# Vision transformer block: patch embedding, attention, mixture-of-experts feed-forward layer

A Trainium2 kernel in raw Bass, and a series of changes to it. Each change is traced through the code, then its result is given.

The kernel embeds 592 tokens from pixel chunks, normalises them, applies twelve-head attention and ends with a shared and gated-expert feed-forward layer. Most matmul operands are split into a high and a low fp16 part, so that the PE sums products of the parts in the PSUM tensor `PS`, whose eight banks are reused from stage to stage. ACT makes most high parts by copies, many of them scaled, DVE makes most low parts by `scalar_tensor_tensor` subtractions and does the statistics, GpSimd takes some low parts and gates, and the sync queue issues most of the loads and the stores. Each engine runs its own stream inside one block, and named semaphores, counted up by `then_inc` and read by `wait_ge`, order every exchange between streams.

## The inputs

The reference program's inputs, by name, type and shape:

~~~text
x: float32 [16, 3, 96, 96]
cls_tok: float32 [1, 1, 192]
L0_tok_ln_gamma: float32 [3840]
L0_tok_ln_beta: float32 [3840]
L0_tok_W: float32 [3840, 192]
L0_tok_b: float32 [192]
L0_attn_w_q: float32 [192, 192]
L0_attn_b_q: float32 [192]
L0_attn_w_k: float32 [192, 192]
L0_attn_b_k: float32 [192]
L0_attn_w_v: float32 [192, 192]
L0_attn_b_v: float32 [192]
L0_attn_w_o: float32 [192, 192]
L0_attn_b_o: float32 [192]
L0_attn_bias_table: float32 [257, 12]
L0_ffn_router_w: float32 [192, 8]
L0_ffn_w_gate: float32 [8, 192, 192]
L0_ffn_w_up: float32 [8, 192, 192]
L0_ffn_w_down: float32 [8, 192, 192]
L0_ffn_ws_gate: float32 [192, 768]
L0_ffn_ws_up: float32 [192, 768]
L0_ffn_ws_down: float32 [768, 192]
L0_ffn_sg_w: float32 [192, 1]
L0_ffn_sg_b: float32 [1]
~~~

## The kernel

This version passes the check below. Parts that the changes do not touch are left out, as marked.

~~~python
from contextlib import ExitStack
import concourse.bass as bass
from concourse import mybir
F32 = mybir.dt.float32
F16 = mybir.dt.float16
ALU = mybir.AluOpType
ACT = mybir.ActivationFunctionType
AX = mybir.AxisListType
P = 128
IMAGES, POSITIONS, D = 16, 37, 192
N = IMAGES * POSITIONS
HALF = N // 2
TILES = 5
NPAD = TILES * P
REST = N - 4 * P
PATCH_DIM = 16 * 16 * 15
EPS = 1e-5
INNER, RING, RK = 6, 2, 96
CHUNKS = INNER + RING
SHIFTS = 5
HEADS, HD = 12, 16
GROUPS, LANES = 3, 4
BLOCK = GROUPS * POSITIONS
QROWS = 64 + POSITIONS
PAIRS = IMAGES // 2
VW = GROUPS * HD + GROUPS
QC, KC, VC, OC, RC = 0, 384, 768, 960, 1152
AW = RC + 9
CROWS = 97
EXPERTS, HID, SHARED = 8, 192, 768
FT = (SHARED + EXPERTS * HID) // P
ST = SHARED // P
PIECES = 3
PT_ = FT // PIECES
SX, SW, SPIX, SPW, SK, SQ, SP_, SV, SCTX, SH = 64.0, 64.0, 16.0, 256.0, 16.0, 4.0, 256.0, 16.0, 16.0, 16.0
XW = SX * SW
GATE_STEP = 6
CONSTS = 128 + 2 * CHUNKS + 1 + D + GROUPS + EXPERTS
FRONT = 3 * P
NORMS = ((0, range(0, 5), 5), (10, range(0, 3), 10), (10, range(3, 5), 15), (20, range(0, 5), 20))
def f_expert(f):
    pair, k = divmod(f - ST, 3)
    return (2 * pair, 2 * pair + 1) if k == 1 else (2 * pair + k // 2, 2 * pair + k // 2)
def kq_product(f):
    half, r = divmod(f, 6)
    return r // GROUPS, r % GROUPS, half
def two_experts(f):
    return f >= ST and (f - ST) % 3 == 1
def vit_kernel(nc, x_inner, x_ring, w_inner, w_ring, gb, consts, j_rev, ind, tok_b, cls, tab,
               aw_a, aw_b, aw_c, f_a, f_b, f_d, gate_rows, out):
    with ExitStack() as ctx:
        def sb(name, shape, dt=F32):
            return ctx.enter_context(nc.sbuf_tensor(name, shape, dt))
        def sem(name):
            return ctx.enter_context(nc.semaphore(name))
        PS = ctx.enter_context(nc.psum_tensor("PS", [P, 8, 512], F32))
# ... lines 57 to 85 left out
        WHC = CHUNKS * (D + 1) // 2
# ... lines 87 to 101 left out
        XC = sb("XC", [CROWS, NPAD], F16)
# ... lines 103 to 106 left out
        WC = sb("WC", [CROWS, AW], F16)
        KFC = 2 * LANES * 4 * BLOCK
# ... lines 109 to 116 left out
        SCOLS = 2 * BLOCK
# ... lines 118 to 128 left out
        PC = PT_ * P
        stage = sb("stage", [P, 4 * PC + PT_ * D])
        piece0 = sb("piece0", [P, 3 * PC + PT_ * D])
        def stages(p):
            r = (stage, stage, xhl)[p]
            ab = r[:, 0:4 * PC].rearrange("p (k g c) -> p k g c", k=2, g=2)
            return ab[:, 0], ab[:, 1], r[:, 4 * PC:4 * PC + PT_ * D].rearrange("p (f d) -> p f d", f=PT_)
        def split(p):
            r = (piece0, slab, xsq)[p]
            up = r[:, 0:3 * PC].bitcast(F16).rearrange("p (k g c) -> p k g c", k=3, g=2)
            dn = r[:, 3 * PC:3 * PC + PT_ * D].bitcast(F16).rearrange("p (k f d) -> p k f d", k=2, f=PT_)
            return up[:, 0], up[:, 1], up[:, 2], dn[:, 0], dn[:, 1]
# ... lines 141 to 144 left out
        GT = sb("GT", [EXPERTS, NPAD])
        work = vhl[:, 0:7 * HALF].rearrange("p (k n) -> p k n", k=7)
        silu, sgate, hf = work[:, 0:2], work[:, 2:4], work[:, 4:7]
        ABUF = 3
# ... lines 149 to 156 left out
        d_gb, d_cst, d_rows, d_tab, d_aw = sem("d_gb"), sem("d_cst"), sem("d_rows"), sem("d_tab"), sem("d_aw")
        d_f = [sem(f"d_f{i}") for i in range(PIECES)]
        d_g = [sem(f"d_g{e}") for e in range(EXPERTS)]
        d_gt, d_out = sem("d_gt"), sem("d_out")
        names = """p_sq p_st p_bw p_main p_bias p_t p_k p_q p_v p_s p_pt p_av p_ct p_wo p_r p_gt p_gu p_dn p_end
                   a_first a_xh a_xsq a_s0 a_ring a_bw a_sqr a_cs a_aw a_wh a_sqrt a_hi a_kh a_q1 a_vh a_exp a_pth a_chi a_e a_dup a_sig a_gt
                   a_fw a_silu a_ah
                   v_one v_ind v_pad v_aw0 v_jm v_jr v_xl v_fold v_wl v_awl v_mk v_stat v_h v_hn v_lo  v_kk v_q2 v_vm v_xr v_sg v_max v_sub
                   v_ptl v_cn v_rd v_clo v_lg v_gate v_gx v_fw v_hf v_acc v_fin v_al v_bn
                   g_pad g_vl g_sg g_al g_dup""".split()
        S = {n: sem(n) for n in names}
        def bank(b, rows=P):
            return PS[0:rows, b, :]
        def xparts(cols, kc=CROWS):
            return [XAh[:, cols], XAh[:, cols], XB[:, cols], XAl[:, cols], XC[0:kc, cols]]
        def cparts(cols):
            return [CAh[:, cols], CAh[:, cols], CB[:, cols], CAl[:, cols], CC[:, cols]]
        def wparts(c0, c1):
            return [WAh[:, c0:c1], WAl[:, c0:c1], WB[:, c0:c1], WAh[:, c0:c1], WC[:, c0:c1]]
        def pair_cols(C, p, rows):
            c0 = 2 * p * POSITIONS
            return C[0:rows, c0:c0 + 2 * POSITIONS].rearrange("p (b q) -> p b q", b=2)
        def pair_queries(b, pr, k, rows):
            c0 = (2 * pr + k) * QROWS
            return PS[0:rows, b, c0:c0 + 2 * 64].rearrange("p (b q) -> p b q", b=2)[:, :, 0:POSITIONS]
        block = ctx.enter_context(nc.Block())
        @block.sync
        def _(sp):
            def load_pixels(i):
                rows, src = (P, x_inner[:, 2 * i:2 * i + 2, :]) if i < 3 else (RK, x_ring)
                sp.dma_start(xsv[0:rows, 2 * i:2 * i + 2, :], src).then_inc(d_x[i], 16)
            def load_weights(i):
                if i < 3:
                    sp.dma_start(slabv[:, :, 2 * i:2 * i + 2, :],
                                 w_inner[:, :, 2 * i:2 * i + 2, :].rearrange("s p c d -> p s c d")).then_inc(d_w[i], 16)
                else:
                    sp.dma_start(wring[0:RK, :, :], w_ring).then_inc(d_w[i], 16)
            sp.dma_start(gbs[:, :, :], gb).then_inc(d_gb, 16)
            for i in range(4):
                load_weights(i)
                load_pixels(i)
            sp.wait_ge(S["v_aw0"], 1)
            sp.dma_start(awst[:, 0, :], aw_a).then_inc(d_aw, 16)
            sp.dma_start(awst[:, 1, :], aw_b).then_inc(d_aw, 16)
            sp.dma_start(awst[0:64, 2, :], aw_c[0:64, :]).then_inc(d_aw, 16)
            for r0 in (64, 96):
                sp.dma_start(awst[r0:r0 + 1, 2, :], aw_c[r0:r0 + 1, :]).then_inc(d_aw, 16)
            for p in range(PIECES):
                if p == 1:
                    sp.wait_ge(S["a_fw"], 6)
                    sp.wait_ge(S["v_fw"], 6)
                if p == 2:
                    sp.wait_ge(S["p_av"], PAIRS)
                cols = slice(p * PC, (p + 1) * PC)
                sa, sbb, sd = stages(p)
                sp.dma_start(sa, f_a[:, :, cols]).then_inc(d_f[p], 16)
                sp.dma_start(sbb, f_b[:, :, cols]).then_inc(d_f[p], 16)
                sp.dma_start(sd, f_d[:, p * PT_:(p + 1) * PT_, :]).then_inc(d_f[p], 16)
            sp.wait_ge(S["a_gt"], 2)
            sp.dma_start(gate_rows[:, :], GT[:, 0:N]).then_inc(d_gt, 16)
            sp.wait_ge(d_gt, 16)
            for e in range(EXPERTS):
                sp.dma_start(Gb[:, e, :], gate_rows[e:e + 1, :].to_broadcast([P, N])).then_inc(d_g[e], 16)
            for t0, t1_ in ((0, 2), (2, 4)):
                sp.wait_ge(S["v_fin"], t1_)
                sp.dma_start(out[t0 * P:t1_ * P, :].rearrange("(t p) d -> p t d", p=P),
                             fin[:, t0:t1_, 0:D]).then_inc(d_out, 16)
            sp.wait_ge(S["v_fin"], TILES)
            sp.dma_start(out[4 * P:N, :], fin[0:REST, 4, 0:D]).then_inc(d_out, 16)
            sp.wait_ge(d_out, 48)
        @block.tensor
        def _(pe):
# ... lines 229 to 242 left out
            def square_rows(i):
# ... lines 244 to 246 left out
                K = P if i < 3 else RK
# ... lines 248 to 254 left out
            def patches(i):
                if i == 0:
                    pe.wait_ge(S["a_cs"], 1)
                K = P if i < 3 else RK
                pe.wait_ge(S["a_xh"], i + 1)
                pe.wait_ge(S["v_xl"], i + 1)
                pe.wait_ge(S["a_wh"], i + 1)
                pe.wait_ge(S["v_wl"], i + 1)
                for j in (2 * i, 2 * i + 1):
                    for n, w in enumerate((wh, wl)):
                        mm(PS[:, 0, 0:D], oneh[0:K, :].to_broadcast([K, P]), w[0:K, j, 0:D],
                           start=(j == 0 and n == 0), stop=(j == CHUNKS - 1 and n == 1), skip_group_check=True)
                    for t in range(TILES):
                        tok = slice(t * P, (t + 1) * P)
                        o = PS[:, 3 + t // 2, 256 * (t % 2):256 * (t % 2) + D + 1]
                        mm(o, xh[0:K, j, tok], wh[0:K, j, :], start=(j == 0 and t % 2 == 0), stop=False,
                           skip_group_check=True)
                        mm(o, xl[0:K, j, tok], wh[0:K, j, :], start=False, stop=False, skip_group_check=True)
                        last = mm(o[:, 0:D], xh[0:K, j, tok], wl[0:K, j, :], start=False, stop=(j == CHUNKS - 1),
                                  skip_group_check=True)
                if i == 3:
                    last.then_inc(S["p_main"], 1)
            for i in range(4):
                beta_rows(i)
                square_rows(i)
                patches(i)
            pe.wait_ge(S["a_sqr"], 1)
            for t in range(TILES):
                last = mm(PS[:, 1, t:t + 1], sqrows[:, t * P:(t + 1) * P], one[:, :], start=(t == 0), stop=True,
                          skip_group_check=True)
            last.then_inc(S["p_st"], 1)
            pe.wait_ge(S["a_bw"], 3)
            pe.wait_ge(d_rows, 80)
            for t in range(TILES):
                tok = slice(t * P, (t + 1) * P)
                mm(PS[:, (6, 6, 7, 7, 2)[t], D * (t % 2):D * (t % 2) + D], inds[:, tok], biasrow[:, :],
                   start=(t % 2 == 0), stop=True, skip_group_check=True).then_inc(S["p_bias"], 1)
            def transposes(n, banks, tiles):
                for t in tiles:
                    pe.wait_ge(S["v_hn"], TILES * n + t + 1)
                    oa = PS[:, banks[0], t * P:(t + 1) * P] if t < 3 else PS[:, banks[2], (t - 3) * P:(t - 2) * P]
                    ob = PS[:, banks[1], t * P:(t + 1) * P] if t < 3 else PS[:, banks[2], (t - 1) * P:t * P]
                    nc.tensor.transpose(oa, hn[:, t, 0:P], ident)
                    pe.wait_ge(S["a_dup"], TILES * n + t + 1)
                    nc.tensor.transpose(ob, hn[:, t, P:2 * P], ident).then_inc(S["p_t"], 1)
            transposes(0, (1, 2, 0), range(3))
            def tokens_ready(n, half, k):
                if k in (0, 2):
                    pe.wait_ge(S["a_hi"], 4 * n + 2 * half + (1 if k == 0 else 2))
                if k in (3, 4):
                    pe.wait_ge(S["v_lo"], 4 * n + 2 * half + (1 if k == 3 else 2))
            pe.wait_ge(S["a_aw"], 3)
            pe.wait_ge(S["v_awl"], 3)
            for f in range(12):
                q, g, half = kq_product(f)
                if f == 3:
                    transposes(0, (1, 2, 0), (3, 4))
                c0 = (QC if q else KC) + g * P
                if f >= 4:
                    q4, g4, half4 = kq_product(f - 4)
                    pe.wait_ge(S["v_q2" if q4 else "v_kk"], GROUPS * half4 + g4 + 1)
                cols = slice(half * HALF, (half + 1) * HALF)
                for i, (w, x) in enumerate(zip(wparts(c0, c0 + P), xparts(cols))):
                    if f in (0, 6):
                        tokens_ready(0, half, i)
                    last = mm(PS[:, 3 + f % 4, 0:HALF], w, x, start=(i == 0), stop=(i == 4))
                last.then_inc(S["p_q" if q else "p_k"], 1)
            def values(i):
                pe.wait_ge(S["v_awl"], 6)
                pe.wait_ge(S["v_xr"], 4 if i < 4 else 8)
                if i >= 4:
                    pe.wait_ge(S["v_vm"], i - 3)
                for b in (0, 1):
                    xr = [x[:, (2 * i + b) * BLOCK:(2 * i + b + 1) * BLOCK] for x in (RAh, RAh, RB, RAl, RC_)]
                    for k, (w, x) in enumerate(zip(wparts(VC, VC + D), xr)):
                        last = mm(PS[0:BLOCK, (7, 0, 1, 2)[i % 4], b * D:(b + 1) * D], x, w,
                                  start=(k == 0 and b == 0), stop=(k == 4), skip_group_check=True)
                last.then_inc(S["p_v"], 1)
# ... lines 333 to 361 left out
            def av(p):
                pe.wait_ge(S["a_pth"], p + 1)
                pe.wait_ge(S["v_ptl"], p + 1)
                pe.wait_ge(S["g_vl"], p + 1)
                if p in (2, 4):
                    pe.wait_ge(S["v_cn"], p)
# ... lines 368 to 378 left out
            def ct(p):
                pe.wait_ge(S["v_cn"], p + 1)
                pe.wait_ge(S["g_dup"], p + 1)
                if p in (2, 4):
                    pe.wait_ge(S["v_clo"], p)
# ... lines 384 to 390 left out
            def wo(t):
                need = min(2 * (t + 1), PAIRS)
                pe.wait_ge(S["v_clo"], need)
                tok = slice(t * P, (t + 1) * P)
                for k, (x, w) in enumerate(zip(cparts(tok), wparts(OC, OC + D))):
                    last = mm(PS[:, (3, 3, 4, 4, 5)[t], D * (t % 2):D * (t % 2) + D], x, w,
                              start=(k == 0 and t % 2 == 0), stop=(k == 4), skip_group_check=True)
                last.then_inc(S["p_wo"], 1)
# ... lines 399 to 464 left out
            def gates(k):
                if k == 0:
                    pe.wait_ge(S["v_gx"], 1)
                else:
                    pe.wait_ge(S["a_gt"], 1)
                for t in (range(4) if k == 0 else (4,)):
                    last = nc.tensor.transpose(PS[0:EXPERTS, 7, t % 4 * P:(t % 4 + 1) * P], Gf[:, t, :], ident)
                last.then_inc(S["p_gt"], 1)
            def down(f):
                pe.wait_ge(S["a_ah"], 2 * f + 2)
                pe.wait_ge(S["g_al"], min(2 * f + 2, 2 * FT - 1))
                if f == FT - 1:
                    pe.wait_ge(S["v_al"], 1)
# ... lines 478 to 500 left out
        def _(act):
            A = nc.scalar.activation
            def squares(i):
                act.wait_ge(d_x[i], 16)
                K = P if i < 3 else RK
                for j in (2 * i, 2 * i + 1):
                    A(xsqv[0:K, j, 0:N], xsv[0:K, j, :], ACT.Square,
                      scale=cntroot[0:K, j:j + 1]).then_inc(S["a_xsq"], 1)
            def pixels(i):
                act.wait_ge(d_x[i], 16)
                K = P if i < 3 else RK
                A(xh[0:K, 2 * i:2 * i + 2, 0:N], xsv[0:K, 2 * i:2 * i + 2, :], ACT.Copy,
                  scale=SPIX).then_inc(S["a_xh"], 1)
# ... lines 514 to 516 left out
            act.wait_ge(S["v_ind"], 1)
            nc.scalar.dma_start(inds[31:P:32, :], ind[0:1, :].to_broadcast([4, NPAD])).then_inc(d_rows, 16)
            nc.scalar.dma_start(inds[0:1, :], ind[0:1, :]).then_inc(d_rows, 16)
            nc.scalar.dma_start(inds[32:33, :], ind[1:2, :]).then_inc(d_rows, 16)
            for r0 in (0, 64):
                nc.scalar.dma_start(tabs[r0:r0 + 36, :, :], tab[0:36]).then_inc(d_tab, 16)
# ... lines 523 to 525 left out
            act.wait_ge(S["v_one"], 1)
            A(small[:, 47, 0:1], one[:, :], ACT.Square).then_inc(S["a_first"], 1)
            act.wait_ge(d_cst, 16)
            A(wh[:, :, D:D + 1].rearrange("p c o -> p (c o)"), cnt, ACT.Copy).then_inc(S["a_cs"], 1)
            act.wait_ge(d_gb, 16)
            def first_shift(i):
# ... lines 532 to 539 left out
            def weights_high(i):
                K = P if i < 3 else RK
                if i < 3:
                    act.wait_ge(S["v_fold"], 2 * (SHIFTS - 1) * (i + 1))
                else:
                    act.wait_ge(S["a_ring"], RING)
                A(wh[0:K, 2 * i:2 * i + 2, 0:D], we[0:K, 2 * i:2 * i + 2, :], ACT.Copy, scale=SPW).then_inc(S["a_wh"], 1)
            first_shift(0)
            pixels(0)
# ... lines 549 to 561 left out
            squares(3)
            act.wait_ge(S["p_bw"], 1)
            A(biasrow[:, :], PS[:, 2, 0:D], ACT.Copy).then_inc(S["a_bw"], 1)
            act.wait_ge(d_rows, 80)
            act.wait_ge(S["a_bw"], 1)
            A(biasrow[0:1, :], tokb[0:1, :], ACT.Copy).then_inc(S["a_bw"], 1)
            A(biasrow[32:33, :], tokb[32:33, :], ACT.Copy).then_inc(S["a_bw"], 1)
            act.wait_ge(S["p_sq"], 1)
            A(sqrows[:, 0:N].rearrange("p (a n) -> p a n", a=2), PS[:, 6:8, 0:HALF], ACT.Copy).then_inc(S["a_sqr"], 1)
            act.wait_ge(d_aw, 80)
            A(WAh[:, :], awst[:, 0, :], ACT.Copy, scale=SW).then_inc(S["a_aw"], 1)
            A(WB[:, :], awst[:, 1, :], ACT.Copy, scale=SW).then_inc(S["a_aw"], 1)
            A(WC[:, :], awst[0:CROWS, 2, :], ACT.Copy, scale=SW).then_inc(S["a_aw"], 1)
            act.wait_ge(S["p_main"], 1)
            A(csum[:, :], PS[:, 0, 0:D], ACT.Copy).then_inc(S["a_cs"], 1)
            def ffn_high(p, q):
                if q == 0:
                    act.wait_ge(d_f[p], 48)
                Ah, _, Bw, Dh, _ = split(p)
                k, m = divmod(q, 2)
                W, st = (Ah, Bw, Dh)[k], stages(p)[k]
                part = slice(3 * m, 3 * m + 3) if k == 2 else slice(m, m + 1)
                A(W[:, part], st[:, part], ACT.Copy, scale=SW).then_inc(S["a_fw"], 1)
            def root(k):
                row, tiles, ready = NORMS[k]
                act.wait_ge(S["v_stat"], ready)
                A(small[:, row + 1, tiles[0]:tiles[-1] + 1], small[:, row, tiles[0]:tiles[-1] + 1],
                  ACT.Sqrt).then_inc(S["a_sqrt"], 1)
            def high_parts(n, banks, part):
# ... lines 591 to 594 left out
                if n == 1 and part == 0:
                    act.wait_ge(S["p_v"], PAIRS)
                A(XAh[:, cols], a, ACT.Copy, scale=SX).then_inc(S["a_hi"], 1)
                A(XB[:, cols], b, ACT.Copy, scale=SX).then_inc(S["a_hi"], 1)
            def copies(n, tiles):
                for t in tiles:
                    act.wait_ge(S["v_hn"], TILES * n + t + 1)
                    A(hn[:, t, D:256], hn[:, t, P:D], ACT.Copy).then_inc(S["a_dup"], 1)
            def kq_high(f):
                q, g, half = kq_product(f)
                cols = slice(half * HALF, (half + 1) * HALF)
                act.wait_ge(S["p_q" if q else "p_k"], GROUPS * half + g + 1)
                if q:
                    A(Q1[:, g, cols], PS[:, 3 + f % 4, 0:HALF], ACT.Copy, scale=SQ / XW).then_inc(S["a_q1"], 1)
                else:
                    A(kh[:, g, cols], PS[:, 3 + f % 4, 0:HALF], ACT.Copy, scale=kscale).then_inc(S["a_kh"], 1)
            root(0)
            ffn_high(0, 0)
# ... lines 613 to 624 left out
            def exps(u):
                act.wait_ge(S["v_sub"], u + 1)
                if u >= 2:
                    act.wait_ge(S["p_pt"], 2 * u - 2)
                A(prob[:, u % 2], sdif[:, u % 2], ACT.Exp, scale=1.0 / (SK * SQ * 4)).then_inc(S["a_exp"], 1)
            act.wait_ge(S["g_pad"], 1)
            A(vh[:, :, :, GROUPS * HD:VW].rearrange("p b r o -> p (b r) o"),
              bones[0:BLOCK, :].unsqueeze(1).to_broadcast([BLOCK, IMAGES * LANES, GROUPS]),
              ACT.Copy).then_inc(S["a_vh"], 1)
            def values_high(i):
                act.wait_ge(S["v_vm"], i + 1)
                A(vh[:, 2 * i:2 * i + 2, :, 0:GROUPS * HD],
                  vm[:, 2 * i:2 * i + 2, :].rearrange("p b (r c) -> p b r c", r=LANES),
                  ACT.Copy).then_inc(S["a_vh"], 1)
            for i in range(4):
                values_high(i)
# ... lines 641 to 645 left out
            def ctx_high(i):
                act.wait_ge(S["p_ct"], 2 * i + 2)
                for k, C in enumerate((CAh, CB)):
                    for pr in (0, 1):
                        last = A(pair_cols(C, 2 * i + pr, P), pair_queries(2 if i < 3 else 7, pr, k, P), ACT.Copy)
                last.then_inc(S["a_chi"], 2)
# ... lines 652 to 675 left out
            def silu_step(i):
                act.wait_ge(S["p_gu"], i + 1)
                if i >= 2:
                    act.wait_ge(S["v_hf"], i - 1)
                A(silu[:, i % 2, :], PS[:, 3 + 2 * (i % 2), 0:HALF], ACT.Silu, scale=1.0 / XW).then_inc(S["a_silu"], 1)
            def act_high(i):
                f, half = divmod(i, 2)
                act.wait_ge(S["v_hf"], i + 1)
                if half == 0 and f >= ABUF:
                    act.wait_ge(S["p_dn"], f - ABUF + 1)
                A(ah[:, f % ABUF, half * HALF:(half + 1) * HALF], hf[:, i % 3, :], ACT.Copy).then_inc(S["a_ah"], 1)
            def gate_copy(k):
                act.wait_ge(S["p_gt"], k + 1)
                c0, c1 = ((0, 512), (512, NPAD))[k]
                A(GT[:, c0:c1], PS[0:EXPERTS, 7, 0:c1 - c0], ACT.Copy).then_inc(S["a_gt"], 1)
            for i in range(2 * FT + 1):
                if 0 <= i - 1 - GATE_STEP < 2:
# ... lines 693 to 695 left out
                if i >= 1:
                    act_high(i - 1)
                if 2 <= i < 6:
                    ffn_high(1, i)
                if i in range(8, 20, 2):
                    ffn_high(2, (i - 8) // 2)
        @block.gpsimd
        def _(pool):
            G = nc.gpsimd
            G.memset(vl[:, :, :, :].rearrange("p b r c -> p (b r c)"), 0.0).then_inc(S["g_pad"], 1)
            pool.wait_ge(S["g_pad"], 1)
            for i in range(PAIRS):
                pool.wait_ge(S["a_vh"], i + 2)
                G.tensor_tensor(vl[:, 2 * i:2 * i + 2, :, 0:GROUPS * HD],
                                vm[:, 2 * i:2 * i + 2, :].rearrange("p b (r c) -> p b r c", r=LANES),
                                vh[:, 2 * i:2 * i + 2, :, 0:GROUPS * HD], ALU.subtract).then_inc(S["g_vl"], 1)
            for p in range(PAIRS):
                pool.wait_ge(S["v_cn"], p + 1)
                G.tensor_copy(cn[:, p, D:256], cn[:, p, P:D]).then_inc(S["g_dup"], 1)
            def gated(i):
                f, half = divmod(i, 2)
                n = i - 2 * ST
                pool.wait_ge(d_g[f_expert(f)[0]], 16)
                pool.wait_ge(S["a_silu"], i + 1)
                if n >= 2:
                    pool.wait_ge(S["v_hf"], i - 1)
                cols = slice(half * HALF, (half + 1) * HALF)
                G.tensor_tensor(sgate[:, i % 2, :], silu[:, i % 2, :], Gb[:, f_expert(f)[0], cols],
                                ALU.mult).then_inc(S["g_sg"], 1)
            def act_low(i):
                f, half = divmod(i, 2)
                cols = slice(half * HALF, (half + 1) * HALF)
                pool.wait_ge(S["a_ah"], i + 1)
                if half == 0 and f >= ABUF:
                    pool.wait_ge(S["p_dn"], f - ABUF + 1)
                G.tensor_tensor(al[:, f % ABUF, cols], hf[:, i % 3, :], ah[:, f % ABUF, cols],
                                ALU.subtract).then_inc(S["g_al"], 1)
            for i in range(2 * FT):
                if 2 * ST <= i < 2 * FT - 2 and not two_experts(i // 2):
                    gated(i)
                if i >= 1:
                    act_low(i - 1)
        @block.vector
        def _(dve):
            V = nc.vector
            V.memset(inds[:, :], 0.0).then_inc(S["v_ind"], 1)
            V.memset(one[:, :], 1.0)
            V.memset(oneh[:, :], 1.0).then_inc(S["v_one"], 1)
            V.memset(awst[64:CROWS, 2, :], 0.0).then_inc(S["v_aw0"], 1)
            V.memset(xh[:, :, N:NPAD], 0.0)
            V.memset(xl[:, :, N:NPAD], 0.0)
# ... lines 747 to 749 left out
            V.memset(mkf[:, :], 0.0).then_inc(S["v_jm"], 1)
            V.memset(sqrows[:, N:NPAD], 0.0).then_inc(S["v_pad"], 1)
            def pixels_low(i):
                K = P if i < 3 else RK
                dve.wait_ge(S["a_xh"], i + 1)
                V.scalar_tensor_tensor(out=xl[0:K, 2 * i:2 * i + 2, 0:N], in0=xsv[0:K, 2 * i:2 * i + 2, :], scalar=SPIX,
                                       in1=xh[0:K, 2 * i:2 * i + 2, 0:N], op0=ALU.mult,
                                       op1=ALU.subtract).then_inc(S["v_xl"], 1)
            dve.wait_ge(d_gb, 16)
            def weights_low(i):
                K = P if i < 3 else RK
                dve.wait_ge(S["a_wh"], i + 1)
                V.scalar_tensor_tensor(out=wl[0:K, 2 * i:2 * i + 2, :], in0=we[0:K, 2 * i:2 * i + 2, :], scalar=SPW,
                                       in1=wh[0:K, 2 * i:2 * i + 2, 0:D], op0=ALU.mult,
                                       op1=ALU.subtract).then_inc(S["v_wl"], 1)
            def fold(i):
                dve.wait_ge(d_w[i], 16)
                for s in range(1, SHIFTS):
                    for j in (2 * i, 2 * i + 1):
                        if s == 1:
                            dve.wait_ge(S["a_s0"], j + 1)
                        else:
                            dve.wait_ge(S["v_fold"], 2 * (SHIFTS - 1) * i + 2 * (s - 2) + j % 2 + 1)
                        V.scalar_tensor_tensor(out=we[:, j, :], in0=slabv[:, s, j, :],
                                               scalar=gbs[:, 0, s * INNER + j:s * INNER + j + 1], in1=we[:, j, :],
                                               op0=ALU.mult, op1=ALU.add).then_inc(S["v_fold"], 1)
            for i in range(3):
                fold(i)
# ... lines 778 to 789 left out
            for r in two:
                V.tensor_reduce(mksum[r, :], tabs[r, :, :], AX.X, ALU.add).then_inc(S["v_jm"], 1)
                V.tensor_scalar(jrep[r, :, :], jrev[r, :].unsqueeze(1).to_broadcast([POSITIONS, 6, POSITIONS]),
                                16.0, None, ALU.mult).then_inc(S["v_jr"], 1)
            dve.wait_ge(S["v_jm"], 3)
            for r in two:
                for c0 in (0, 64):
                    V.tensor_scalar(mkf[r, c0:c0 + POSITIONS], mksum[r, :], 16.0 / HEADS, None,
                                    ALU.mult).then_inc(S["v_jm"], 1)
            dve.wait_ge(S["v_jm"], 7)
            for r in two:
                V.tensor_copy(mk[r, :], mkf[r, :]).then_inc(S["v_jm"], 1)
            dve.wait_ge(S["v_jm"], 9)
            V.tensor_tensor(mk[two[1], :], mkf[two[1], :], mk[two[1], :], ALU.subtract).then_inc(S["v_mk"], 1)
            def attention_low(k, c0, c1):
                W, hi, rows = ((WAl, WAh, slice(0, P)), (WB, WB, slice(64, P)), (WC, WC, slice(96, CROWS)))[k]
                dve.wait_ge(S["a_aw"], k + 1)
                V.scalar_tensor_tensor(out=W[rows, c0:c1], in0=awst[rows, k, c0:c1], scalar=SW, in1=hi[rows, c0:c1],
                                       op0=ALU.mult, op1=ALU.subtract).then_inc(S["v_awl"], 1)
            def ffn_low(p, q):
                Ah, Al, Bw, Dh, Dl = split(p)
                k, m = divmod(q, 2)
                W, hi, st, r0 = (Al, Bw, Dl)[k], (Ah, Bw, Dh)[k], stages(p)[k], (0, 64, 0)[k]
                part = slice(3 * m, 3 * m + 3) if k == 2 else slice(m, m + 1)
                dve.wait_ge(S["a_fw"], 6 * p + q + 1)
                V.scalar_tensor_tensor(out=W[r0:P, part], in0=st[r0:P, part], scalar=SW, in1=hi[r0:P, part],
                                       op0=ALU.mult, op1=ALU.subtract).then_inc(S["v_fw"], 1)
            stat = [0]
            def step(instruction):
                instruction.then_inc(S["v_stat"], 1)
                stat[0] += 1
                dve.wait_ge(S["v_stat"], stat[0])
# ... lines 822 to 832 left out
            def centred(t):
                V.scalar_tensor_tensor(out=t1[:, t, :], in0=csum[:, :], scalar=small[:, 6, t:t + 1],
                                       in1=PS[:, 3 + t // 2, 256 * (t % 2):256 * (t % 2) + D], op0=ALU.mult,
                                       op1=ALU.add).then_inc(S["v_h"], 1)
            dve.wait_ge(S["p_main"], 1)
            step(V.tensor_scalar(nmean, PS[:, 3:6, :].rearrange("p a (b c) -> p (a b) c", b=2)[:, 0:TILES, D],
                                 -1.0 / PATCH_DIM, None, ALU.mult))
            V.tensor_tensor(nsq, nmean, nmean, ALU.mult).then_inc(S["v_stat"], 1)
            stat[0] += 1
            dve.wait_ge(S["a_cs"], 2)
            for t in range(4):
                centred(t)
# ... lines 845 to 854 left out
            def residual(n, op, tiles):
                src = (h1, h2)[n]
                for t in tiles:
                    op(t).then_inc(S["v_h"], 1)
                for t in tiles:
                    dve.wait_ge(S["v_h"], TILES * (n + 1) + t + 1)
                    V.bn_stats(bst[:, t, :], src[:, t, :]).then_inc(S["v_bn"], 1)
                    bn[0] += 1
            def variances(k):
                row, tiles, _ = NORMS[k]
                dve.wait_ge(S["v_bn"], bn[0])
                for t in tiles:
                    V.bn_aggr(mv[:, t, :], bst[:, t, :]).then_inc(S["v_bn"], 1)
                bn[0] += len(tiles)
                dve.wait_ge(S["v_bn"], bn[0])
                step(V.tensor_scalar(small[:, row, tiles[0]:tiles[-1] + 1], mv[:, tiles[0]:tiles[-1] + 1, 1], EPS, None,
                                     ALU.add))
            def normed(n, tiles):
                src, row = (h1, h2)[n], 10 * (n + 1)
                for t in tiles:
                    V.tensor_scalar(hn[:, t, 0:D], src[:, t, :], mv[:, t, 0:1], small[:, row + 9, t:t + 1],
                                    ALU.subtract, ALU.mult).then_inc(S["v_hn"], 1)
            def low_parts(n, banks, part):
                a, b = ((PS[:, banks[0], 0:FRONT], PS[0:64, banks[1], 0:FRONT]) if part == 0 else
                        (PS[:, banks[2], 0:2 * P], PS[0:64, banks[2], 2 * P:4 * P]))
                cols = slice(0, FRONT) if part == 0 else slice(FRONT, NPAD)
                for k, (dst, src, hi) in enumerate(((XAl[:, cols], a, XAh[:, cols]), (XC[0:64, cols], b, XB[0:64, cols]))):
                    dve.wait_ge(S["a_hi"], 4 * n + (k + 1 if part == 0 else 4))
                    V.scalar_tensor_tensor(out=dst, in0=src, scalar=SX, in1=hi, op0=ALU.mult,
                                           op1=ALU.subtract).then_inc(S["v_lo"], 1)
            dve.wait_ge(S["v_h"], TILES)
            def add_patches(t):
                dve.wait_ge(S["p_bias"], (2, 2, 4, 4, 5)[t])
                return V.scalar_tensor_tensor(
                    out=h1[:, t, :], in0=t1[:, t, :], scalar=small[:, 9, t:t + 1],
                    in1=PS[:, (6, 6, 7, 7, 2)[t], D * (t % 2):D * (t % 2) + D], op0=ALU.mult, op1=ALU.add)
            residual(0, add_patches, (0, 1, 2))
            variances(1)
            residual(0, add_patches, (3, 4))
            rsqrt(1)
            normed(0, range(3))
            attention_low(0, 0, VC)
            attention_low(1, 0, VC)
            attention_low(2, 0, VC)
            variances(2)
            def kq_low(f):
                q, g, half = kq_product(f)
                cols = slice(half * HALF, (half + 1) * HALF)
                if q:
                    dve.wait_ge(S["a_q1"], GROUPS * half + g + 1)
                    V.scalar_tensor_tensor(out=Q2[:, g, cols], in0=PS[:, 3 + f % 4, 0:HALF], scalar=SQ / XW,
                                           in1=Q1[:, g, cols], op0=ALU.mult, op1=ALU.subtract).then_inc(S["v_q2"], 1)
                else:
                    dve.wait_ge(S["a_kh"], GROUPS * half + g + 1)
                    V.scalar_tensor_tensor(out=KK[:, g, cols], in0=PS[:, 3 + f % 4, 0:HALF], scalar=SK / XW,
                                           in1=kh[:, g, cols], op0=ALU.mult, op1=ALU.add).then_inc(S["v_kk"], 1)
            def thrice(i, half):
                R, X = ((RAh, XAh), (RAl, XAl), (RB, XB), (RC_, XC))[i]
                if i == 0:
                    dve.wait_ge(S["v_lo"], 2 + 2 * half)
                c0 = half * GROUPS * HALF
                V.tensor_copy(R[:, c0:c0 + GROUPS * HALF].rearrange("p (b g q) -> p b g q", b=PAIRS, g=GROUPS),
                              X[:, half * HALF:(half + 1) * HALF].rearrange("p (b q) -> p b q", b=PAIRS).unsqueeze(
                                  2).to_broadcast([X.shape[0], PAIRS, GROUPS, POSITIONS])).then_inc(S["v_xr"], 1)
            rsqrt(2)
            low_parts(0, (1, 2, 0), 0)
            normed(0, (3, 4))
            attention_low(0, VC, AW)
            kq_low(0)
            attention_low(1, VC, AW)
            attention_low(2, VC, AW)
            kq_low(1)
            kq_low(2)
            low_parts(0, (1, 2, 0), 1)
            for f in range(3, 12):
                kq_low(f)
                if 3 <= f < 7:
                    thrice(f - 3, 0)
                if 7 <= f < 11:
                    thrice(f - 7, 1)
            def differences(u):
# ... lines 936 to 941 left out
                V.tensor_tensor(sdif[:, u % 2].rearrange("p r (h k) -> p r h k", k=POSITIONS), s,
                                mx[:, u % 2].unsqueeze(3).to_broadcast([QROWS, LANES, 6, POSITIONS]),
                                ALU.subtract).then_inc(S["v_sub"], 1)
            def own_values(i):
                dve.wait_ge(S["p_v"], i + 1)
                V.scalar_tensor_tensor(
                    out=vm[:, 2 * i:2 * i + 2, :],
                    in0=PS[0:BLOCK, (7, 0, 1, 2)[i % 4], 0:2 * D].rearrange("p (b d) -> p b d", b=2), scalar=SV / XW,
                    in1=bmask[0:BLOCK, :].unsqueeze(1).to_broadcast([BLOCK, 2, D]), op0=ALU.mult,
                    op1=ALU.mult).then_inc(S["v_vm"], 1)
            def pt_low(p):
                dve.wait_ge(S["a_pth"], p + 1)
                V.scalar_tensor_tensor(out=PTl[:, p].rearrange("p r q -> p (r q)"),
                                       in0=PS[0:BLOCK, (7, 0)[p % 2], 0:LANES * QROWS], scalar=SP_,
                                       in1=PTh[:, p].rearrange("p r q -> p (r q)"), op0=ALU.mult,
                                       op1=ALU.subtract).then_inc(S["v_ptl"], 1)
            def normalise(p):
                dve.wait_ge(S["p_av"], p // 2 * 2 + 2)
# ... lines 960 to 996 left out
            def add_attention(t):
                dve.wait_ge(S["p_wo"], (2, 2, 4, 4, 5)[t])
                return V.scalar_tensor_tensor(
                    out=h2[:, t, :], in0=PS[:, (3, 3, 4, 4, 5)[t], D * (t % 2):D * (t % 2) + D],
                    scalar=1.0 / (SCTX * SW), in1=h1[:, t, :], op0=ALU.mult, op1=ALU.add)
# ... lines 1002 to 1017 left out
            def gstep(instruction):
                instruction.then_inc(S["v_gate"], 1)
                gate[0] += 1
                dve.wait_ge(S["v_gate"], gate[0])
            def over8(v):
                return v.unsqueeze(2).to_broadcast([P, TILES, 8])
# ... lines 1024 to 1033 left out
            def choose_first():
                gstep(V.tensor_tensor(g8[:, 2], l8, over8(m1), ALU.is_equal))
                gstep(V.tensor_tensor(g8[:, 3], g8[:, 2], rank, ALU.mult))
                gstep(V.tensor_reduce(s1, g8[:, 3], AX.X, ALU.max))
                gstep(V.tensor_tensor(g8[:, 4], rank, over8(s1), ALU.is_equal))
            def second_largest():
                gstep(V.scalar_tensor_tensor(out=g8[:, 5], in0=g8[:, 4], scalar=-3e38, in1=l8, op0=ALU.mult,
                                             op1=ALU.add))
                gstep(V.tensor_reduce(m2, g8[:, 5], AX.X, ALU.max))
                gstep(V.tensor_tensor(g8[:, 6], g8[:, 5], over8(m2), ALU.is_equal))
            def choose_second():
                gstep(V.tensor_tensor(g8[:, 7], g8[:, 6], rank, ALU.mult))
                gstep(V.tensor_reduce(s2, g8[:, 7], AX.X, ALU.max))
                gstep(V.tensor_tensor(g8[:, 8], rank, over8(s2), ALU.is_equal))
                gstep(V.tensor_tensor(g8[:, 9], g8[:, 8], g8[:, 4], ALU.add))
            def gate_sum():
                dve.wait_ge(S["a_e"], 1)
                gstep(V.tensor_tensor(g8[:, 10], g8[:, 9], g8[:, 1], ALU.mult))
                gstep(V.tensor_reduce(den, g8[:, 10], AX.X, ALU.add))
                gstep(V.reciprocal(rd_, den))
# ... lines 1054 to 1061 left out
            def product(i):
# ... lines 1063 to 1075 left out
                elif f >= ST:
                    dve.wait_ge(S["g_sg"], 4 * ((f - ST) // 3) + (f - ST) % 3 + half + 1)
                if f >= ST:
                    src = sgate
                if i >= 3:
                    dve.wait_ge(S["g_al"], i - 2)
                V.scalar_tensor_tensor(out=hf[:, i % 3, :], in0=PS[:, 4 + 2 * (i % 2), 0:HALF], scalar=SH / XW,
                                       in1=src[:, i % 2, :], op0=ALU.mult, op1=ALU.mult).then_inc(S["v_hf"], 1)
            for i in range(2 * FT):
# ... lines 1085 to 1099 left out
                if i == 2 * ST + 3:
                    dve.wait_ge(S["p_dn"], ST)
                    for t in range(TILES):
                        V.scalar_tensor_tensor(out=acc[:, t, :], in0=PS[:, t // 2, D * (t % 2):D * (t % 2) + D],
                                               scalar=small[:, 38, t:t + 1], in1=h2[:, t, :], op0=ALU.mult,
                                               op1=ALU.add).then_inc(S["v_acc"], 1)
            dve.wait_ge(S["a_ah"], 2 * FT)
            V.tensor_tensor(al[:, (FT - 1) % ABUF, HALF:N], hf[:, (2 * FT - 1) % 3, :],
                            ah[:, (FT - 1) % ABUF, HALF:N], ALU.subtract).then_inc(S["v_al"], 1)
            for t in range(TILES):
                dve.wait_ge(S["p_end"], t // 2 + 1)
# ... lines 1111 to 1125 left out
def _chunks(a, n):
    return a.reshape(n, -1, a.shape[-1]).swapaxes(0, 1)
def _pad_rows(a, rows=P):
    import numpy as np
    out = np.zeros((rows,) + a.shape[1:], a.dtype)
    out[:a.shape[0]] = a
    return out
def _layouts(x, cls_tok, L0_tok_ln_gamma, L0_tok_ln_beta, L0_tok_W, L0_tok_b, L0_attn_w_q, L0_attn_b_q, L0_attn_w_k,
# ... lines 1134 to 1158 left out
    consts = np.concatenate([
        np.eye(P), cnt, np.where(rows % 32 < HD, 0, -SK / XW)[:, None], np.tile(own, (1, LANES)),
# ... lines 1161 to 1190 left out
def kernel(**inputs):
# ... lines 1192 to 1196 left out
    for name, a in _layouts(**{k: _np.asarray(v) for k, v in inputs.items()}).items():
        a = _np.ascontiguousarray(a)
        arrays[f"in_{name}_dram"] = a
        aps[name] = nc.dram_tensor(f"in_{name}_dram", a.shape, mybir.dt.from_np(a.dtype), kind="ExternalInput").ap()
    out = nc.dram_tensor("out_0_dram", (N, D), F32, kind="ExternalOutput").ap()
    gate_rows = nc.dram_tensor("gate_rows_dram", (EXPERTS, N), F32).ap()
# ... lines 1203 to 1206 left out
~~~

## The check

Each version is built for the chip and then run in the instruction-level simulator with its race detector on. The run must end, and the outputs must be finite and agree with the reference within bounds. A version can fail by a data race (a PSUM bank conflict among them), a semaphore race, a deadlock, NaN or inf, wrong values, a read of memory that it has not written, or a refusal by the build. The simulator fills memory that was never written with NaN and refuses most reads of bytes that still belong to an earlier tile.

## Change 1, to the kernel above

~~~diff
--- before.py
+++ after.py
@@ -262,7 +262,7 @@
                 pe.wait_ge(S["v_wl"], i + 1)
                 for j in (2 * i, 2 * i + 1):
                     for n, w in enumerate((wh, wl)):
-                        mm(PS[:, 0, 0:D], oneh[0:K, :].to_broadcast([K, P]), w[0:K, j, 0:D],
+                        mm(PS[:, 1, 64:64 + D], oneh[0:K, :].to_broadcast([K, P]), w[0:K, j, 0:D],
                            start=(j == 0 and n == 0), stop=(j == CHUNKS - 1 and n == 1), skip_group_check=True)
                     for t in range(TILES):
                         tok = slice(t * P, (t + 1) * P)
@@ -280,7 +280,7 @@
                 patches(i)
             pe.wait_ge(S["a_sqr"], 1)
             for t in range(TILES):
-                last = mm(PS[:, 1, t:t + 1], sqrows[:, t * P:(t + 1) * P], one[:, :], start=(t == 0), stop=True,
+                last = mm(PS[:, 1, t:t + 1], sqrows[:, t * P:(t + 1) * P], one[:, :], start=False, stop=True,
                           skip_group_check=True)
             last.then_inc(S["p_st"], 1)
             pe.wait_ge(S["a_bw"], 3)
~~~

The change moves the column-sum matmuls in `patches` from bank 0 to columns 64 onward of bank 1 and issues every `sqrows` matmul with `start=False`. Two things are to be checked: whether the has-written bits of `PS[:, 1, 0:TILES]` are clear when the `sqrows` matmuls arrive, and whether the ACT copy into `csum` reads the columns that those matmuls in `patches` write.

In `patches(0)` the column-sum matmul with `j == 0` and `n == 0` has `start=True` and writes 128 partitions of bank 1. The Trainium skill's page "PSUM — Partial Sum Buffer" states that such a matmul clears the written bits of the whole bank in each quadrant it writes. All 16 column-sum matmuls set bits in columns 64 to 255 only. The token products go to banks 3 to 5, and the beta and square sums are read from banks 2, 6 and 7. The five `sqrows` matmuls thus find columns 0 to 4 clear and overwrite them, so the first place holds.

`A(csum[:, :], PS[:, 0, 0:D], ACT.Copy)` is unchanged. It waits for `p_main` 1 and reads bank 0, columns 0 to 191, where the column sums no longer go. The `transposes` of tiles 3 and 4 write bank 0, but they wait for `v_hn` 4. DVE raises that only behind `dve.wait_ge(S["a_cs"], 2)`, and this copy supplies that second count. The copy therefore reads words of `PS` that this kernel has not written; a chip would give `csum` leftovers.

Verdict: it reads memory that it has not written, or goes out of bounds.

Result: the version read memory that it had not written, or went out of bounds.

~~~text
RuntimeError: Attempt to read data for psum tensor PS (id: 1) accessed memory that's uninitialized
~~~

## Change 2, to the kernel above

~~~diff
--- before.py
+++ after.py
@@ -320,7 +320,7 @@
                     last = mm(PS[:, 3 + f % 4, 0:HALF], w, x, start=(i == 0), stop=(i == 4))
                 last.then_inc(S["p_q" if q else "p_k"], 1)
             def values(i):
-                pe.wait_ge(S["v_awl"], 6)
+                pe.wait_ge(S["v_awl"], 4)
                 pe.wait_ge(S["v_xr"], 4 if i < 4 else 8)
                 if i >= 4:
                     pe.wait_ge(S["v_vm"], i - 3)
~~~

The change lowers the `v_awl` count that `values` waits for on the PE from 6 to 4. Two things are to be checked: whether the wait on `v_xr` already places the `attention_low` writes to columns from `VC` of `WB` and `WC` before the reads in `values`, and whether the reads of `wparts(OC, OC + D)` in `wo` stay ordered after those same writes.

The DVE stream calls `attention_low` six times. Calls four to six write columns `VC` to `AW` of `WAl`, `WB` and `WC`, so `v_awl` 4 covers `WAl` alone. `values(0)` to `values(3)` also wait for `v_xr` 4, raised by the fourth `thrice`, at `f` equal to 6. Between `attention_low(2, VC, AW)` and that `thrice` stand eleven DVE instructions: `kq_low(1)` to `kq_low(6)`, two from `low_parts` and three `thrice` copies. The Trainium skill's page "VectorE: DVE Perf Modes" gives a model in which an instruction whose output starts in another quadrant than the last output into the same memory is held until every earlier Vector instruction has finished. `kq_low(1)`, which writes `KK` from partition 0 directly after row 96 of `WC` was written, is held in this way. The fourth `thrice` is a later DVE instruction than these writes, so `v_xr` 4 follows the writes to `WB` and `WC`, and the later wait of 8 follows them too.

`wo` reads columns 960 to 1151, which the same three calls wrote, and its wait on `v_clo` is untouched. The context it multiplies comes from `ct`, behind `v_cn`, `p_av`, `g_vl` 1, `a_vh` 2, `v_vm` 1 and `p_v` 1. `values(0)` raises that last count, so PE has already passed `v_xr` 4 when `wo` runs. Both reads stay ordered.

Verdict: it passes the check.

Result: the version passed the check.

## Change 3, on top of change 2

~~~diff
--- before.py
+++ after.py
@@ -163,7 +163,7 @@
                    a_fw a_silu a_ah
                    v_one v_ind v_pad v_aw0 v_jm v_jr v_xl v_fold v_wl v_awl v_mk v_stat v_h v_hn v_lo  v_kk v_q2 v_vm v_xr v_sg v_max v_sub
                    v_ptl v_cn v_rd v_clo v_lg v_gate v_gx v_fw v_hf v_acc v_fin v_al v_bn
-                   g_pad g_vl g_sg g_al g_dup""".split()
+                   g_awl g_pad g_vl g_sg g_al g_dup""".split()
         S = {n: sem(n) for n in names}
         def bank(b, rows=P):
             return PS[0:rows, b, :]
@@ -262,7 +262,7 @@
                 pe.wait_ge(S["v_wl"], i + 1)
                 for j in (2 * i, 2 * i + 1):
                     for n, w in enumerate((wh, wl)):
-                        mm(PS[:, 0, 0:D], oneh[0:K, :].to_broadcast([K, P]), w[0:K, j, 0:D],
+                        mm(PS[:, 1, 64:64 + D], oneh[0:K, :].to_broadcast([K, P]), w[0:K, j, 0:D],
                            start=(j == 0 and n == 0), stop=(j == CHUNKS - 1 and n == 1), skip_group_check=True)
                     for t in range(TILES):
                         tok = slice(t * P, (t + 1) * P)
@@ -280,14 +280,14 @@
                 patches(i)
             pe.wait_ge(S["a_sqr"], 1)
             for t in range(TILES):
-                last = mm(PS[:, 1, t:t + 1], sqrows[:, t * P:(t + 1) * P], one[:, :], start=(t == 0), stop=True,
+                last = mm(PS[:, 1, t:t + 1], sqrows[:, t * P:(t + 1) * P], one[:, :], start=False, stop=True,
                           skip_group_check=True)
             last.then_inc(S["p_st"], 1)
             pe.wait_ge(S["a_bw"], 3)
             pe.wait_ge(d_rows, 80)
             for t in range(TILES):
                 tok = slice(t * P, (t + 1) * P)
-                mm(PS[:, (6, 6, 7, 7, 2)[t], D * (t % 2):D * (t % 2) + D], inds[:, tok], biasrow[:, :],
+                mm(PS[:, (6, 6, 7, 7, 0)[t], D * (t % 2):D * (t % 2) + D], inds[:, tok], biasrow[:, :],
                    start=(t % 2 == 0), stop=True, skip_group_check=True).then_inc(S["p_bias"], 1)
             def transposes(n, banks, tiles):
                 for t in tiles:
@@ -304,7 +304,8 @@
                 if k in (3, 4):
                     pe.wait_ge(S["v_lo"], 4 * n + 2 * half + (1 if k == 3 else 2))
             pe.wait_ge(S["a_aw"], 3)
-            pe.wait_ge(S["v_awl"], 3)
+            pe.wait_ge(S["v_awl"], 2)
+            pe.wait_ge(S["g_awl"], 2)
             for f in range(12):
                 q, g, half = kq_product(f)
                 if f == 3:
@@ -568,12 +569,12 @@
             A(biasrow[32:33, :], tokb[32:33, :], ACT.Copy).then_inc(S["a_bw"], 1)
             act.wait_ge(S["p_sq"], 1)
             A(sqrows[:, 0:N].rearrange("p (a n) -> p a n", a=2), PS[:, 6:8, 0:HALF], ACT.Copy).then_inc(S["a_sqr"], 1)
+            act.wait_ge(S["p_main"], 1)
+            A(csum[:, :], PS[:, 1, 64:64 + D], ACT.Copy).then_inc(S["a_cs"], 1)
             act.wait_ge(d_aw, 80)
             A(WAh[:, :], awst[:, 0, :], ACT.Copy, scale=SW).then_inc(S["a_aw"], 1)
             A(WB[:, :], awst[:, 1, :], ACT.Copy, scale=SW).then_inc(S["a_aw"], 1)
             A(WC[:, :], awst[0:CROWS, 2, :], ACT.Copy, scale=SW).then_inc(S["a_aw"], 1)
-            act.wait_ge(S["p_main"], 1)
-            A(csum[:, :], PS[:, 0, 0:D], ACT.Copy).then_inc(S["a_cs"], 1)
             def ffn_high(p, q):
                 if q == 0:
                     act.wait_ge(d_f[p], 48)
@@ -702,6 +703,11 @@
         @block.gpsimd
         def _(pool):
             G = nc.gpsimd
+            pool.wait_ge(S["a_aw"], 3)
+            G.tensor_scalar(awst[96:97, 2, :], awst[96:97, 2, :], SW, None, ALU.mult).then_inc(S["g_awl"], 1)
+            pool.wait_ge(S["g_awl"], 1)
+            G.tensor_tensor(WC[96:97, :], awst[96:97, 2, :], WC[96:97, :], ALU.subtract).then_inc(S["g_awl"], 1)
+            pool.wait_ge(S["g_awl"], 2)
             G.memset(vl[:, :, :, :].rearrange("p b r c -> p (b r c)"), 0.0).then_inc(S["g_pad"], 1)
             pool.wait_ge(S["g_pad"], 1)
             for i in range(PAIRS):
@@ -802,7 +808,7 @@
             dve.wait_ge(S["v_jm"], 9)
             V.tensor_tensor(mk[two[1], :], mkf[two[1], :], mk[two[1], :], ALU.subtract).then_inc(S["v_mk"], 1)
             def attention_low(k, c0, c1):
-                W, hi, rows = ((WAl, WAh, slice(0, P)), (WB, WB, slice(64, P)), (WC, WC, slice(96, CROWS)))[k]
+                W, hi, rows = ((WAl, WAh, slice(0, P)), (WB, WB, slice(64, P)))[k]
                 dve.wait_ge(S["a_aw"], k + 1)
                 V.scalar_tensor_tensor(out=W[rows, c0:c1], in0=awst[rows, k, c0:c1], scalar=SW, in1=hi[rows, c0:c1],
                                        op0=ALU.mult, op1=ALU.subtract).then_inc(S["v_awl"], 1)
@@ -887,7 +893,7 @@
                 dve.wait_ge(S["p_bias"], (2, 2, 4, 4, 5)[t])
                 return V.scalar_tensor_tensor(
                     out=h1[:, t, :], in0=t1[:, t, :], scalar=small[:, 9, t:t + 1],
-                    in1=PS[:, (6, 6, 7, 7, 2)[t], D * (t % 2):D * (t % 2) + D], op0=ALU.mult, op1=ALU.add)
+                    in1=PS[:, (6, 6, 7, 7, 0)[t], D * (t % 2):D * (t % 2) + D], op0=ALU.mult, op1=ALU.add)
             residual(0, add_patches, (0, 1, 2))
             variances(1)
             residual(0, add_patches, (3, 4))
@@ -895,7 +901,6 @@
             normed(0, range(3))
             attention_low(0, 0, VC)
             attention_low(1, 0, VC)
-            attention_low(2, 0, VC)
             variances(2)
             def kq_low(f):
                 q, g, half = kq_product(f)
@@ -922,7 +927,6 @@
             attention_low(0, VC, AW)
             kq_low(0)
             attention_low(1, VC, AW)
-            attention_low(2, VC, AW)
             kq_low(1)
             kq_low(2)
             low_parts(0, (1, 2, 0), 1)
~~~

The change moves the column sums to bank 1 and the fifth bias tile to bank 0, copies `csum` earlier, and hands the low part of `WC` row 96 from DVE to GpSimd under `g_awl`. Two things are to be checked: whether the `csum` copy and the `sqrows` matmuls can share bank 1 safely, and whether `g_awl` covers every column of `WC` row 96 that the PE reads.

The last matmul of `patches(3)` raises `p_main`. PE then waits for `a_sqr` 1 and issues five `sqrows` matmuls into `PS[:, 1, 0:TILES]`. ACT raises `a_sqr` with its copy into `sqrows`, and its next instruction is the moved `csum` copy, which waits only for `p_main` 1 and reads `PS[:, 1, 64:64 + D]`. The written bits are in order, since the `start=True` matmul at `j == 0` cleared bank 1. The timing is not: `p_main` precedes the five writes, and `p_st`, which the fifth one raises, is not awaited before the copy.

Both accesses span 128 partitions of bank 1. The Trainium skill's page "PSUM — Partial Sum Buffer" states that two engines collide in one bank and quadrant even on disjoint columns, so the first place breaks, and on a chip the copy can return wrong sums.

At the second place GpSimd scales and subtracts all 1161 columns of row 96, with a wait for `g_awl` 1 between, and PE waits for 2 before `for f in range(12)`. That covers every column. The ACT read and the PE writes in bank 1 remain unordered.

Verdict: it fails with a data race.

Result: the version failed with a data race.

~~~text
PsumBankConflict: PSUM bank conflict (core 0): Activation READ(PS) and the earlier PE WRITE(PS) both use PSUM bank 1, partitions 0-31, and nothing orders them: the earlier instruction is PE instruction #189 and engine Activation is only synchronized with PE instructions through #184. Two engines may not access one 2048-byte PSUM bank within the same 32-partition quadrant at the same time, reads included and whether or not their bytes overlap (here partitions 0-127 on PE and 0-127 on Activation): the bank is one single-ported RAM per partition and the hardware does not arbitrate. On trn2 the NEFF runs to completion and NRT reports TRAINIUM_NC_ERROR_TYPE_PSUM_COLLISION (NRT_EXEC_COMPLETED_WITH_ERR, code 1004), a colliding read can return corrupted data and a colliding Activation or DVE write is mostly dropped; measured for every pairing of a PE write, an Activation read or write and a DVE read or write in one block, clean across quadrants and across banks. Order the two with a semaphore wait, or put them on different banks. (neuron-cc's scheduler fences such pairs, in a pass concourse does not run; Tile serializes the accesses to each PSUM bank.)
[cut]
~~~
